# A change to a kernel

A Trainium2 kernel in raw Bass. Each change is traced through the code before it is run; then its result is given, and at the end why.

## The inputs

From the reference program:

~~~python
kernel_name = 'mk_lm_tower_d1_tok_ids1024_r4_df337a'
~~~

The reference program's inputs, by name, type and shape:

~~~text
x: int32 [8, 512]
L0_tok_weight: float32 [8000, 256]
L0_attn_w_aq: float32 [256, 8, 128]
L0_attn_w_ak: float32 [256, 8, 128]
L0_attn_w_av: float32 [256, 8, 128]
L0_attn_w_ao: float32 [8, 128, 256]
L0_ffn_Wr: float32 [256, 8]
L0_ffn_W1: float32 [8, 256, 1024]
L0_ffn_b1: float32 [8, 1024]
L0_ffn_W2: float32 [8, 1024, 256]
L0_ffn_b2: float32 [8, 256]
~~~

## The kernel

This version passes the check below. Parts that the changes do not touch are left out, as marked.

~~~python
import concourse.bass as bass
from concourse import mybir
from concourse.alu_op_type import AluOpType as ALU
from contextlib import ExitStack
F32 = mybir.dt.float32
F32R = mybir.dt.float32r
BF16 = mybir.dt.bfloat16
I32 = mybir.dt.int32
ACT = mybir.ActivationFunctionType
AX = mybir.AxisListType
P = 128
B, T, M = 8, 512, 256
H, D = 8, 128
VOCAB = 8000
N = B * T
TB = T // P
KT = M // P
NB = N // P
E, DI, TOPK = 8, 1024, 1024
EPS = 1e-5
ROWS = [(3, 0, 0, 0), (2, 1, 0, 512), (0, 1, 384, 896), (1, 0, 0, 1024)]
P_COL = {ib: col for ib, _, _, col in ROWS}
ROW_AT = {ib: k for k, (ib, _, _, _) in enumerate(ROWS)}
P_COLS = sum((ib + 1) * P for ib in range(TB))
PT_COL = {0: 0, 1: 512, 2: 896, 3: 1152}
T_FILLS = [([(2, 2), (2, 3), (3, 3)], 896), ([(0, 0), (0, 1), (0, 2), (0, 3)], 0),
           ([(1, 1), (1, 2), (1, 3)], 512)]
V_SLOT = {0: [0, 1], 1: [2], 2: [3], 3: [4], 4: [5], 5: [6], 6: [7], 7: []}
def build_attention(nc, a, ident, h2, x2, wr, shared):
    ctx = ExitStack()
    with ctx:
        def sb(name, shape, dt=F32):
            return ctx.enter_context(nc.sbuf_tensor(name, shape, dt))
        def sem(name):
            return ctx.enter_context(nc.semaphore(name))
# ... lines 36 to 47 left out
        mean_var = sb("mean_var", [P, TB, 2])
# ... lines 49 to 52 left out
        xT = [sb(f"xT_{p}", [P, KT, T], F32R) for p in ("hi", "lo")]
        q_cos, q_sin = sb("q_cos", [P, T]), sb("q_sin", [P, T])
        k_cos, k_sin = sb("k_cos", [P, T]), sb("k_sin", [P, T])
        qT = [sb(f"qT_{p}", [P, 2, T], F32R) for p in ("hi", "lo")]
        kT = [sb(f"kT_{p}", [P, 2, T], F32R) for p in ("hi", "lo")]
        v = [sb(f"v_{p}", [P, 2 * TB, 4 * D], F32R) for p in ("hi", "lo")]
        prob = sb("prob", [P, 2, P_COLS])
        mask_f = prob[:, 0, 0:P]
        row_min = sb("row_min", [P, 2, TB])
        row_sum = sb("row_sum", [P, 2, TB])
        row_inv = sb("row_inv", [P, 2, TB])
        pT = [sb(f"pT_{p}", [P, P_COLS], F32R) for p in ("hi", "lo")]
        oT = [sb(f"oT_{p}", [P, T], F32R) for p in ("hi", "lo")]
        bank = [ctx.enter_context(nc.psum_tensor(f"bank{i}", [P, 512], F32)) for i in range(8)]
        proj_ps, s_ps, r_ps = bank[0:2], bank[2:4], bank[6:8]
        o_ps, t_ps = bank[4], [bank[5], bank[4], bank[5]]
        names = """wq_in wk_in wv_in wo_in tables_in w_hi w_lo consts
            ids_in emb_in res_in stats_done aggr_done var_eps rstd_done xn_ready xt_tr xt_hi xt_lo
            q_proj k_proj v_proj q_rope k_rope q_add k_add q_hi k_hi q_lo k_lo v_hi v_lo
            s_done s_min exp_done inv_done norm_done t_done t_hi t_lo o_done o_hi o_lo
            out_done r_evac
            stats2_done aggr2_done var2_eps rstd2_done apart""".split()
        s = {n: sem(n) for n in names} | shared
        block = ctx.enter_context(nc.Block())
        def after(eng, name, count):
            if isinstance(count, int) and count <= 0:
                return
            eng.wait_ge(s[name], count)
        def alone(eng):
            eng.sem_inc(s["apart"], 1)
        def batches(eng, body):
            body(0, range(8), lambda h: h >= 0)
            with eng.Fori(1, B - 1) as b:
                body(b, range(8), lambda h: True)
            body(B - 1, range(11), lambda h: h < H)
        wsrc = {k: a[f"w{k}"].rearrange("(t p) n -> p t n", p=P) for k in "qkv"}
        wraw = {k: x2[:, 8 * i:8 * i + 8, :].rearrange("p (t g) m -> p t (g m)", t=KT)
                for i, k in enumerate("qkv")}
        wraw_o = x2[:, 24:32, :]
        out_b = a["out"].rearrange("(b p) m -> p b m", p=P)
        rows_b = a["rows"].rearrange("(b p) m -> p b m", p=P)
        @block.sync
        def _(sp):
            sp.dma_start(ids[:], a["ids"][0]).then_inc(s["ids_in"], 16)
            sp.dma_start(ident[:], a["ident"][:, :]).then_inc(s["tables_in"], 16)
            sp.dma_start(mask_f, a["mask"][:, :]).then_inc(s["tables_in"], 16)
            sp.dma_start(rope_k[:], a["rope"][:, :, :]).then_inc(s["tables_in"], 16)
            for k in "qkv":
                if k == "v":
                    sp.wait_ge(s["emb_in"], 16 * TB)
                sp.dma_start(wraw[k], wsrc[k]).then_inc(s[f"w{k}_in"], 16)
            sp.dma_start(wraw_o, a["wo"].rearrange("h d m -> d h m")).then_inc(s["wo_in"], 16)
            sp.dma_start(wr[:], a["wr"].rearrange("(t p) e -> p t e", p=P))\
                .then_inc(s["wr_in"], 16)
            def store_h2(b):
                after(sp, "r_evac", b + 1)
                sp.dma_start(out_b[:, bass.ds(b * TB, TB), :], h2[:]).then_inc(s["h2_out"], 16)
            def store_x2(b):
                after(sp, "x2_ready", TB * (b + 1))
                sp.dma_start(rows_b[:, bass.ds(b * TB, TB), 0:M], x2[:, bass.ds(b * TB, TB), :])\
                    .then_inc(s["x2_out"], 16)
            def body(b, slots, ok):
                if not (isinstance(b, int) and b == 0):
                    store_h2(b - 1)
                after(sp, "r_evac", b)
                after(sp, "emb_in", (b + 1) * 16 * TB)
                sp.dma_start(emb_res[:], emb[:]).then_inc(s["res_in"], 16)
                if len(slots) == H:
                    sp.dma_start(ids[:], a["ids"][b + 1]).then_inc(s["ids_in"], 16)
                if not (isinstance(b, int) and b == 0):
                    store_x2(b - 1)
            batches(sp, body)
            store_h2(B - 1)
        @block.gpsimd
        def _(pool):
            nc.gpsimd.memset(neg_half[:], -0.5).then_inc(s["consts"], 1)
            def gather(b, blocks):
                after(pool, "ids_in", (b + 1) * 16)
                after(pool, "res_in", b * 16)
# ... lines 132 to 174 left out
            def body(b, slots, ok):
                for h in slots:
                    n = b * H + h
                    live = ok(h) and h < H
                    if live:
                        add(b, h, "q")
                    if ok(h - 2):
                        after(pool, "inv_done", 2 * (n - 2) + 2)
                        norm(b, h - 2, [3])
                    if live:
                        low(b, h, "q")
                        add(b, h, "k")
                        low(b, h, "k")
                    if len(slots) == H and h in (3, 4, 5):
                        gather(b + 1, [h - 3])
                    if len(slots) == H and h == 6:
                        rsqrt(b + 1)
                    if ok(h - 1):
                        after(pool, "inv_done", 2 * (n - 1) + 1)
                        norm(b, h - 1, [0, 1, 2])
                    if len(slots) == H and h == 5:
                        gather(b + 1, [3])
                    if h == 4 and not (isinstance(b, int) and b == 0):
                        rsqrt2(b - 1)
            batches(pool, body)
        @block.scalar
        def _(act):
            def hi_of(out, in_, name):
                nc.scalar.activation(out, in_, ACT.Copy).then_inc(s[name], 1)
# ... lines 204 to 208 left out
            def xt(b):
                for kt in range(KT):
                    after(act, "xt_tr", KT * b + kt + 1)
                    hi_of(xT[0][:, kt, :], proj_ps[kt][:], "xt_hi")
            def exp(b, h, k):
                n = b * H + h
                ib, bk, pc, col = ROWS[k]
                w = (ib + 1) * P
                after(act, "s_min", TB * n + (1, 3, 3, 4)[k])
                after(act, "t_done", 3 * (n - 2) + 3)
                nc.scalar.activation(prob[:, h % 2, col:col + w], s_ps[bk][:, pc:pc + w], ACT.Exp,
                                     bias=row_min[:, h % 2, k:k + 1], scale=-1.0,
                                     accum_out=row_sum[:, h % 2, k:k + 1]).then_inc(s["exp_done"], 1)
# ... lines 222 to 236 left out
                after(act, "v_proj", 2 * TB * b + t + 1)
                after(act, "o_done", (b - 1) * H + 4 * (t // TB) + 4)
                hi_of(v[0][:, t, :], proj_ps[i][:], "v_hi")
            for k in "qk":
                act.wait_ge(s[f"w{k}_in"], 16)
                hi_of(w_qkv[k][0][:], wraw[k], "w_hi")
            xt(0)
# ... lines 244 to 275 left out
                        t_high(b, h - 2, 2)
                    if ok(h - 1):
                        exp(b, h - 1, 3)
            batches(act, body)
        @block.vector
        def _(dve):
            def low_of(out, in_, hi, name):
                nc.vector.tensor_tensor(out, in_, hi.bitcast(F32), ALU.subtract)\
                    .then_inc(s[name], 1)
            def stats_of(b, blocks):
                after(dve, "emb_in", (b + 1) * 16 * TB)
                for tb in blocks:
# ... lines 288 to 345 left out
            def aggregate2(b):
                after(dve, "stats2_done", 2 * b + 2)
                alone(dve)
                for tb in range(TB):
                    last = nc.vector.bn_aggr(mean_var2[:, tb, :], stats2[:, tb, :])
                last.then_inc(s["aggr2_done"], 1)
            def normalise2(b, blocks):
                after(dve, "rstd2_done", b + 1)
                if isinstance(b, int) and b == 0:
                    dve.wait_ge(s["w_lo"], 4)
                for tb in blocks:
                    nc.vector.tensor_scalar(
                        x2[:, bass.ds(b * TB + tb, 1), :].rearrange("p o m -> p (o m)"),
                        h2[:, tb, :], mean_var2[:, tb, 0:1], rstd2[:, tb:tb + 1],
                        ALU.subtract, ALU.mult).then_inc(s["x2_ready"], 1)
            def layernorm2(b, h, half):
                if isinstance(b, int) and b == 0 or h >= H:
# ... lines 363 to 435 left out
        def _(pe):
            PARTS = [(0, 0), (0, 1), (1, 0)]
# ... lines 438 to 451 left out
            def project(b, h, x):
                n = b * H + h
                ps = proj_ps[0 if x == "q" else 1]
                if h == 0:
                    after(pe, "xt_lo", KT * (b + 1))
                elif x == "q":
                    after(pe, "v_lo", 2 * TB * b + V_SLOT[h - 1][-1] + 1)
                elif h == 1:
                    after(pe, "v_lo", 2 * TB * b + 2)
                else:
                    after(pe, "k_rope", n)
                products(ps[:], [([w[:, kt, h * D:(h + 1) * D] for w in w_qkv[x]],
                                  [t[:, kt, :] for t in xT]) for kt in range(KT)])\
                    .then_inc(s[f"{x}_proj"], 1)
            def values(b, h, i):
# ... lines 467 to 521 left out
                                    stop=hh == H - 1 and ib % 2 == 1)
                if half:
                    last.then_inc(s["out_done"], 1)
            pe.wait_ge(s["tables_in"], 48)
            xt(0)
            def body(b, slots, ok):
                for h in slots:
                    n = b * H + h
                    live = ok(h) and h < H
                    if live:
                        if isinstance(b, int) and b == 0 and h == 0:
                            pe.wait_ge(s["w_lo"], 1)
                        project(b, h, "q")
                        if isinstance(b, int) and b == 0 and h == 0:
# ... lines 536 to 565 left out
                        scores(b, h - 1, [3])
                    if ok(h - 2):
                        turn(b, h - 2, 2)
            batches(pe, body)
LIST_A = 32
CH = TOPK // P
HALF = 512
DT = DI // P
ROW = M + E
def build_router(nc, a, ident, h2, x2, wr, score, score_rows, shared):
    ctx = ExitStack()
    with ctx:
        def sb(name, shape, dt=F32):
            return ctx.enter_context(nc.sbuf_tensor(name, shape, dt))
        NG = NB // TB
        xT = sb("r_xT", [P, 2, KT, TB * P])
        lT = sb("r_lT", [E, 2, TB * P])
        top = sb("r_top", [P, NB])
        total = sb("r_total", [P, NB])
        logit = sb("r_logit", [P, NB, E])
        stats, mean_var = sb("r_stats", [P, TB, 6]), sb("r_mean_var", [P, TB, 2])
        rstd, neg_half = sb("r_rstd", [P, TB]), sb("r_neg_half", [P, TB])
        x_ps = [[ctx.enter_context(nc.psum_tensor(f"rx{i}{kt}", [P, TB * P], F32))
                 for kt in range(KT)] for i in range(2)]
        lT_ps = [ctx.enter_context(nc.psum_tensor(f"r_lT_ps{i}", [E, TB * P], F32))
                 for i in range(2)]
        l_ps = ctx.enter_context(nc.psum_tensor("r_logits", [P, NB, E], F32))
        names = "r_tr r_copy0 r_copy1 r_logitsT r_lT r_logits_done r_step r_exp r_score r_const r_aggr r_eps r_rstd".split()
        s = {n: ctx.enter_context(nc.semaphore(n)) for n in names} | shared
        block = ctx.enter_context(nc.Block())
        @block.sync
        def _(sp):
            sp.wait_ge(s["x2_ready"], NB)
            sp.dma_start(a["rows"].rearrange("(b p) m -> p b m", p=P)[:, NB - TB:NB, 0:M],
                         x2[:, NB - TB:NB, :]).then_inc(s["x2_out"], 16)
            sp.wait_ge(s["r_score"], 1)
            sp.dma_start(a["rows"].rearrange("(b p) m -> p b m", p=P)[:, :, M:ROW],
                         score_rows[:]).then_inc(s["score_out"], 16)
            sp.wait_ge(s["h2_out"], 16 * B)
            sp.wait_ge(s["x2_out"], 16 * B)
        @block.gpsimd
        def _(pool):
            nc.gpsimd.memset(neg_half[:], -0.5).then_inc(s["r_const"], 1)
            pool.wait_ge(s["r_const"], 1)
            pool.wait_ge(s["r_aggr"], 1)
            nc.gpsimd.tensor_scalar(rstd[:], mean_var[:, :, 1], EPS, None, ALU.add)\
                .then_inc(s["r_eps"], 1)
            pool.wait_ge(s["r_eps"], 1)
            nc.gpsimd.tensor_tensor(rstd[:], rstd[:], neg_half[:], ALU.pow)\
                .then_inc(s["r_rstd"], 1)
        @block.vector
        def _(dve):
            step = [0]
            def chained(ins):
                step[0] += 1
                ins.then_inc(s["r_step"], 1)
                dve.wait_ge(s["r_step"], step[0])
            def copy_half(g):
                dve.wait_ge(s["r_tr"], 2 * g + 2)
                if g >= 2:
                    dve.wait_ge(s["r_logitsT"], g - 1)
                nc.vector.tensor_copy(xT[:, g % 2, 1, :], x_ps[g % 2][1][:])\
                    .then_inc(s["r_copy1"], 1)
            for tb in range(TB):
                last = nc.vector.bn_stats(stats[:, tb, :], h2[:, tb, :])
            chained(last)
            for tb in range(TB):
                last = nc.vector.bn_aggr(mean_var[:, tb, :], stats[:, tb, :])
            last.then_inc(s["r_aggr"], 1)
            for g in range(2):
                copy_half(g)
            dve.wait_ge(s["r_rstd"], 1)
            for tb in range(TB):
                nc.vector.tensor_scalar(x2[:, NB - TB + tb, :], h2[:, tb, :], mean_var[:, tb, 0:1],
                                        rstd[:, tb:tb + 1], ALU.subtract, ALU.mult)\
                    .then_inc(s["x2_ready"], 1)
            for g in range(2, NG):
                copy_half(g)
            dve.wait_ge(s["r_logits_done"], NG)
            chained(nc.vector.tensor_reduce(top[:], l_ps[:], AX.X, ALU.max))
            nc.vector.tensor_tensor(logit[:], l_ps[:], top[:].unsqueeze(2).to_broadcast([P, NB, E]),
                                    ALU.subtract).then_inc(s["r_exp"], 1)
            dve.wait_ge(s["r_exp"], 2)
            chained(nc.vector.tensor_reduce(total[:], logit[:], AX.X, ALU.add))
            chained(nc.vector.reciprocal(total[:], total[:]))
            nc.vector.tensor_tensor(score_rows[:], logit[:],
                                    total[:].unsqueeze(2).to_broadcast([P, NB, E]), ALU.mult)\
                .then_inc(s["r_score"], 1)
            nc.vector.tensor_tensor(score[:].rearrange("p e b -> p b e"), logit[:],
                                    total[:].unsqueeze(2).to_broadcast([P, NB, E]), ALU.mult)\
                .then_inc(s["r_score"], 1)
        @block.scalar
        def _(act):
            for g in range(NG + 1):
                if g < NG:
                    act.wait_ge(s["r_tr"], 2 * g + 1)
                    if g >= 2:
                        act.wait_ge(s["r_logitsT"], g - 1)
                    nc.scalar.activation(xT[:, g % 2, 0, :], x_ps[g % 2][0][:], ACT.Copy)\
                        .then_inc(s["r_copy0"], 1)
                if g >= 1:
                    u = g - 1
                    act.wait_ge(s["r_logitsT"], u + 1)
                    if u >= 2:
                        act.wait_ge(s["r_logits_done"], u - 1)
                    nc.scalar.activation(lT[:, u % 2, :], lT_ps[u % 2][:], ACT.Copy)\
                        .then_inc(s["r_lT"], 1)
            act.wait_ge(s["r_exp"], 1)
            nc.scalar.activation(logit[:], logit[:], ACT.Exp).then_inc(s["r_exp"], 1)
        @block.tensor
        def _(pe):
            pe.wait_ge(s["wr_in"], 16)
            for g in range(NG + 2):
                if g < NG:
                    pe.wait_ge(s["x2_ready"], TB * (g + 1))
                    for kt in range(KT):
                        if g >= 2:
                            pe.wait_ge(s[f"r_copy{kt}"], g - 1)
                        for tb in range(TB):
                            last = nc.tensor.transpose(x_ps[g % 2][kt][:, tb * P:(tb + 1) * P],
                                                       x2[:, TB * g + tb, kt * P:(kt + 1) * P],
                                                       ident[:])
                        last.then_inc(s["r_tr"], 1)
                if 1 <= g <= NG:
                    u = g - 1
                    if u >= 2:
                        pe.wait_ge(s["r_lT"], u - 1)
                    for kt in range(KT):
                        pe.wait_ge(s[f"r_copy{kt}"], u + 1)
                        last = nc.tensor.matmul(lT_ps[u % 2][:], wr[:, kt, :], xT[:, u % 2, kt, :],
                                                start=kt == 0, stop=kt == KT - 1)
                    last.then_inc(s["r_logitsT"], 1)
                if g >= 2:
                    u = g - 2
                    pe.wait_ge(s["r_lT"], u + 1)
                    for tb in range(TB):
                        last = nc.tensor.transpose(l_ps[:, TB * u + tb, :],
                                                   lT[:, u % 2, tb * P:(tb + 1) * P],
                                                   ident[0:E, 0:E])
                    last.then_inc(s["r_logits_done"], 1)
def build_experts(nc, a, ident, score, shared):
    ctx = ExitStack()
    with ctx:
        def sb(name, shape, dt=F32):
            return ctx.enter_context(nc.sbuf_tensor(name, shape, dt))
        def ps(name, shape=(P, 512)):
            return ctx.enter_context(nc.psum_tensor(name, list(shape), F32))
        groups_f, groups = sb("groups_f", [P, 2, P]), sb("groups", [P, 2, P], BF16)
        EH = 2
        scoreT = sb("scoreT", [P, EH, P])
        least = sb("least", [P, EH], I32)
# ... lines 717 to 741 left out
        list_tok = sb("list_tok", [LIST_A, LIST_A])
        list_f = sb("list_f", [LIST_A, LIST_A])
        tokens = [sb(f"tokens{i}", [P, CH], I32) for i in range(2)]
        raw1, raw2 = sb("raw1", [P, KT, DI]), sb("raw2", [P, DT, M])
        w1 = [[sb(f"w1_{i}{p}", [P, KT, DI], F32R) for p in ("hi", "lo")] for i in range(2)]
        w2 = [[sb(f"w2_{i}{p}", [P, DT, M], F32R) for p in ("hi", "lo")] for i in range(2)]
        b1_rows = sb("b1_rows", [E * DT, P])
        b1 = sb("b1", [P, E * DT])
        b1_e = [sb(f"b1_e{i}", [P, DT]) for i in range(2)]
        b2 = sb("b2", [P, E, M])
        got = [sb(f"got{i}", [P, CH, ROW]) for i in range(2)]
        gate = [sb(f"gate{i}", [P, CH]) for i in range(2)]
        xT = [[sb(f"e_xT{i}{p}", [P, KT, TOPK], F32R) for p in ("hi", "lo")] for i in range(2)]
# ... lines 755 to 757 left out
        up_ps = [ps("up0"), ps("up1")]
        y_ps = [[ps("y00"), ps("y01")], [ps("y10"), ps("y11")]]
        x_ps, l_ps = ps("x_ps"), ps("l_ps")
        names = """c_in b2_in c_const c_step counted totalled marked ranked turned b1_tr b1_ready
            raw_in w_hi2 w_lo2 up_done down_done h_hi h_lo e_xt_tr e_xt_hi e_xt_lo hot_ready listed
            tok_ready rows_in0 rows_in1 gate_ready y_b2 y_gated added0 added1 l_chain e_apart""".split()
        s = {n: ctx.enter_context(nc.semaphore(n)) for n in names} | shared
        block = ctx.enter_context(nc.Block())
        def after(eng, name, count):
            if isinstance(count, int) and count <= 0:
                return
            eng.wait_ge(s[name], count)
        def alone(eng):
            eng.sem_inc(s["e_apart"], 1)
        STEPS = 2 * DT
        RING = 4
        ITERATIONS = 15
        LAG = 2
# ... lines 776 to 783 left out
        def wide(x):
            return x.unsqueeze(2).to_broadcast([P, E, NB])
        @block.sync
        def _(sp):
            sp.dma_start(groups_f[:], a["groups"][:, :, :]).then_inc(s["c_in"], 16)
            sp.dma_start(b1_rows[:], a["b1"].rearrange("e (t p) -> (e t) p", p=P))\
                .then_inc(s["c_in"], 16)
            sp.dma_start(b2[:], a["b2"].rearrange("(o e) m -> o e m", o=1).to_broadcast([P, E, M]))\
                .then_inc(s["b2_in"], 16)
            def load(e):
                after(sp, "w_lo2", 2 * e)
                sp.dma_start(raw1[:], a["w1"][e].rearrange("(t p) n -> p t n", p=P))\
                    .then_inc(s["raw_in"], 16)
                sp.dma_start(raw2[:], a["w2"][e].rearrange("(t p) m -> p t m", p=P))\
                    .then_inc(s["raw_in"], 16)
            load(0)
            experts(sp, lambda e, i, more: load(e + 1) if more else None)
            for half in range(2):
                sp.wait_ge(s[f"added{half}"], 16 * TB * E)
        @block.gpsimd
        def _(pool):
            nc.gpsimd.iota(iota_i[:], [[1, LIST_A]], base=0, channel_multiplier=0)\
                .then_inc(s["c_const"], 1)
            nc.gpsimd.iota(blk_i[:], [[1, NB]], base=0, channel_multiplier=0)\
                .then_inc(s["c_const"], 1)
# ... lines 809 to 846 left out
            def body(e, i, more):
                if not (isinstance(e, int) and e == 0):
                    add(e - 1, 1 - i, 1)
                if more:
                    gather(e + 1, 1 - i)
                add(e, i, 0)
# ... lines 853 to 857 left out
            def chained(ins):
                step[0] += 1
                ins.then_inc(s["c_step"], 1)
                dve.wait_ge(s["c_step"], step[0])
# ... lines 862 to 870 left out
            nc.vector.tensor_copy(b1[:], l_ps[:, 0:E * DT]).then_inc(s["b1_ready"], 1)
# ... lines 872 to 1013 left out
            def body(e, i, more):
                for t in range(STEPS):
                    k = e * STEPS + t
                    if more and t >= 12:
                        xt_low(e + 1, 1 - i, t - 12)
                    if more and t == 15:
                        gates(e + 1, 1 - i)
                    if isinstance(e, int) and e == 0 and t in (3, 4):
                        xt_low(0, 0, t - 1)
                    if isinstance(e, int) and e == 0 and t == 4:
                        gates(0, 0)
                    after(dve, "h_hi", k + 1)
                    low(hT[1][:, t % RING, :], hid[:, t % 2, :],
                        hT[0][:, t % RING, :], "h_lo")
                    if t == LAG and not (isinstance(e, int) and e == 0):
                        results(e - 1, 1)
                    if t == DT + LAG:
                        results(e, 0)
                    if more:
                        if t == 0:
                            one_hots(e + 1)
                        if t == 5:
                            write_list(e + 1, 1 - i)
                            first_bias(e + 1, 1 - i)
                        if t in (6, 8):
                            split_weights(e + 1, 1 - i, (t - 6) // 2)
# ... lines 1040 to 1043 left out
            def hi_of(out, in_, name):
                nc.scalar.activation(out, in_, ACT.Copy).then_inc(s[name], 1)
# ... lines 1046 to 1059 left out
            def body(e, i, more):
                after(act, "b1_ready", e + 2)
                for t in range(STEPS):
                    k = e * STEPS + t
                    if more and t >= 12:
                        xt_high(e + 1, 1 - i, t - 12)
                    if isinstance(e, int) and e == 0 and t in (3, 4):
                        xt_high(0, 0, t - 1)
                    bias = b1_e[i][:, t % DT:t % DT + 1]
                    after(act, "up_done", k + 1)
                    after(act, "h_lo", k - 1)
                    nc.scalar.activation(hid[:, t % 2, :], up_ps[t % 2][:], ACT.Gelu, bias=bias)
                    after(act, "down_done", k - (RING - 1))
                    nc.scalar.activation(hT[0][:, t % RING, :], up_ps[t % 2][:], ACT.Gelu,
                                         bias=bias).then_inc(s["h_hi"], 1)
                    if more:
                        if t in (5, 7):
                            split_weights(e + 1, 1 - i, (t - 5) // 2)
            experts(act, body)
        @block.tensor
        def _(pe):
            PARTS = [(0, 0), (0, 1), (1, 0)]
# ... lines 1082 to 1148 left out
            def body(e, i, more):
                for t in range(STEPS):
                    if t == 0:
                        after(pe, "e_xt_lo", 4 * e + 2)
                        after(pe, "w_lo2", 2 * e + 2)
                    if t == DT:
                        after(pe, "e_xt_lo", 4 * e + 4)
                    up(e, i, t)
                    if t >= LAG:
                        down(e, i, t - LAG)
                    elif not (isinstance(e, int) and e == 0):
                        down(e - 1, 1 - i, STEPS + t - LAG)
                    if more and t == 2:
                        write_list(e + 1)
                    if more and 11 <= t < 15:
                        turn(e + 1, 1 - i, t - 11)
                    if isinstance(e, int) and e == 0 and t in (2, 3):
                        turn(0, 0, t)
# ... lines 1167 to 1169 left out
def build(nc, a):
    ctx = ExitStack()
    with ctx:
        def sb(name, shape):
            return ctx.enter_context(nc.sbuf_tensor(name, shape, F32))
        score, score_rows = sb("score", [P, E, NB]), sb("score_rows", [P, NB, E])
        ident = sb("ident", [P, P])
        shared = {n: ctx.enter_context(nc.semaphore(n))
                  for n in "wr_in x2_ready h2_out x2_out score_out".split()}
        with (nc.sbuf_tensor("x2", [P, NB, M], F32) as x2, nc.sbuf_tensor("h2", [P, TB, M], F32) as h2,
              nc.sbuf_tensor("wr", [P, KT, E], F32) as wr):
            build_attention(nc, a, ident, h2, x2, wr, shared)
            build_router(nc, a, ident, h2, x2, wr, score, score_rows, shared)
        build_experts(nc, a, ident, score, shared)
def kernel(x, L0_tok_weight, L0_attn_w_aq, L0_attn_w_ak, L0_attn_w_av, L0_attn_w_ao,
           L0_ffn_Wr, L0_ffn_W1, L0_ffn_b1, L0_ffn_W2, L0_ffn_b2):
    import numpy as np
# ... lines 1187 to 1208 left out
    a = {k: nc.dram_tensor(f"in_{k}", v.shape, mybir.dt.from_np(v.dtype), kind="ExternalInput").ap()
         for k, v in arrays.items()}
    a["out"] = nc.dram_tensor("out_0", (N, M), F32, kind="ExternalOutput").ap()
    a["rows"] = nc.dram_tensor("routed_rows", (N, ROW), F32, kind="Internal").ap()
# ... lines 1213 to 1216 left out
~~~

## The check

Each version is built for the chip and then run in the instruction-level simulator with its race detector on. The run must end, and the outputs must be finite and agree with the reference within bounds. A version can fail by a data race, a semaphore race, a deadlock, NaN or inf, wrong values, a read of memory that it has not written, or a refusal by the build. The simulator fills memory that was never written with NaN and refuses most reads of bytes that still belong to an earlier tile. The race detector takes semaphore waits and drains, with what follows from them, as order. Queue order serves between TensorE's matmuls and transposes, except in the row-tile case below; on another engine it does not order a compute instruction's write after an earlier compute instruction's read, whatever the distance. It also counts as data races, when nothing orders them, two engines on one PSUM bank and 32-partition quadrant, reads included; two matmuls from different row tiles of one tiling mode into one bank and quadrant; and two Pool instructions in which different Q7 cores both read or both write the same 16 partitions, the cores being counted from each operand's start partition. A wait on an engine's compute instruction covers its earlier compute instructions. Most reads of SBUF or PSUM bytes last written under another tensor's name are refused, padding included.

## Change 1, to the kernel above

~~~diff
--- before.py
+++ after.py
@@ -26,7 +26,7 @@
 T_FILLS = [([(2, 2), (2, 3), (3, 3)], 896), ([(0, 0), (0, 1), (0, 2), (0, 3)], 0),
            ([(1, 1), (1, 2), (1, 3)], 512)]
 V_SLOT = {0: [0, 1], 1: [2], 2: [3], 3: [4], 4: [5], 5: [6], 6: [7], 7: []}
-def build_attention(nc, a, ident, h2, x2, wr, shared):
+def build_attention(nc, a, ident, h2, x2_pair, x2, x2T, wr, logit, early, shared):
     ctx = ExitStack()
     with ctx:
         def sb(name, shape, dt=F32):
@@ -57,7 +57,7 @@
         kT = [sb(f"kT_{p}", [P, 2, T], F32R) for p in ("hi", "lo")]
         v = [sb(f"v_{p}", [P, 2 * TB, 4 * D], F32R) for p in ("hi", "lo")]
         prob = sb("prob", [P, 2, P_COLS])
-        mask_f = prob[:, 0, 0:P]
+        mask_f = k_cos[:, 0:P]
         row_min = sb("row_min", [P, 2, TB])
         row_sum = sb("row_sum", [P, 2, TB])
         row_inv = sb("row_inv", [P, 2, TB])
@@ -66,12 +66,13 @@
         bank = [ctx.enter_context(nc.psum_tensor(f"bank{i}", [P, 512], F32)) for i in range(8)]
         proj_ps, s_ps, r_ps = bank[0:2], bank[2:4], bank[6:8]
         o_ps, t_ps = bank[4], [bank[5], bank[4], bank[5]]
+        l_ps = proj_ps[1][:, 0:TB * E]
         names = """wq_in wk_in wv_in wo_in tables_in w_hi w_lo consts
             ids_in emb_in res_in stats_done aggr_done var_eps rstd_done xn_ready xt_tr xt_hi xt_lo
             q_proj k_proj v_proj q_rope k_rope q_add k_add q_hi k_hi q_lo k_lo v_hi v_lo
             s_done s_min exp_done inv_done norm_done t_done t_hi t_lo o_done o_hi o_lo
             out_done r_evac
-            stats2_done aggr2_done var2_eps rstd2_done apart""".split()
+            stats2_done aggr2_done var2_eps rstd2_done apart x2_tr x2_copied l_done l_kept""".split()
         s = {n: sem(n) for n in names} | shared
         block = ctx.enter_context(nc.Block())
         def after(eng, name, count):
@@ -82,13 +83,16 @@
             eng.sem_inc(s["apart"], 1)
         def batches(eng, body):
             body(0, range(8), lambda h: h >= 0)
-            with eng.Fori(1, B - 1) as b:
+            body(1, range(8), lambda h: True)
+            with eng.Fori(2, B - 1) as b:
                 body(b, range(8), lambda h: True)
             body(B - 1, range(11), lambda h: h < H)
         wsrc = {k: a[f"w{k}"].rearrange("(t p) n -> p t n", p=P) for k in "qkv"}
-        wraw = {k: x2[:, 8 * i:8 * i + 8, :].rearrange("p (t g) m -> p t (g m)", t=KT)
-                for i, k in enumerate("qkv")}
-        wraw_o = x2[:, 24:32, :]
+        wraw = {"q": early["raw1"][:],
+                "k": early["raw2"][:].rearrange("p (t g) m -> p t (g m)", t=KT),
+                "v": x2_pair[:].rearrange("p t n -> p (t n)").rearrange("p (t n) -> p t n", t=KT)}
+        wraw_o = prob[:].rearrange("p i c -> p (i c)")[:, 0:H * M]\
+            .rearrange("p (h m) -> p h m", h=H)
         out_b = a["out"].rearrange("(b p) m -> p b m", p=P)
         rows_b = a["rows"].rearrange("(b p) m -> p b m", p=P)
         @block.sync
@@ -104,13 +108,15 @@
             sp.dma_start(wraw_o, a["wo"].rearrange("h d m -> d h m")).then_inc(s["wo_in"], 16)
             sp.dma_start(wr[:], a["wr"].rearrange("(t p) e -> p t e", p=P))\
                 .then_inc(s["wr_in"], 16)
+            sp.dma_start(early["groups_f"][:], a["groups"][:, :, :]).then_inc(s["c_in"], 16)
+            sp.dma_start(early["b1_rows"][:], a["b1"].rearrange("e (t p) -> (e t) p", p=P))\
+                .then_inc(s["c_in"], 16)
             def store_h2(b):
                 after(sp, "r_evac", b + 1)
                 sp.dma_start(out_b[:, bass.ds(b * TB, TB), :], h2[:]).then_inc(s["h2_out"], 16)
             def store_x2(b):
                 after(sp, "x2_ready", TB * (b + 1))
-                sp.dma_start(rows_b[:, bass.ds(b * TB, TB), 0:M], x2[:, bass.ds(b * TB, TB), :])\
-                    .then_inc(s["x2_out"], 16)
+                sp.dma_start(rows_b[:, bass.ds(b * TB, TB), 0:M], x2).then_inc(s["x2_out"], 16)
             def body(b, slots, ok):
                 if not (isinstance(b, int) and b == 0):
                     store_h2(b - 1)
@@ -122,6 +128,10 @@
                 if not (isinstance(b, int) and b == 0):
                     store_x2(b - 1)
             batches(sp, body)
+            sp.dma_start(early["raw1"][:], a["w1"][0].rearrange("(t p) n -> p t n", p=P))\
+                .then_inc(s["raw_in"], 16)
+            sp.dma_start(early["raw2"][:], a["w2"][0].rearrange("(t p) m -> p t m", p=P))\
+                .then_inc(s["raw_in"], 16)
             store_h2(B - 1)
         @block.gpsimd
         def _(pool):
@@ -214,6 +224,8 @@
                 n = b * H + h
                 ib, bk, pc, col = ROWS[k]
                 w = (ib + 1) * P
+                if isinstance(b, int) and b == 0 and h == 0 and k == 0:
+                    act.wait_ge(s["w_lo"], 4)
                 after(act, "s_min", TB * n + (1, 3, 3, 4)[k])
                 after(act, "t_done", 3 * (n - 2) + 3)
                 nc.scalar.activation(prob[:, h % 2, col:col + w], s_ps[bk][:, pc:pc + w], ACT.Exp,
@@ -237,6 +249,15 @@
                 after(act, "v_proj", 2 * TB * b + t + 1)
                 after(act, "o_done", (b - 1) * H + 4 * (t // TB) + 4)
                 hi_of(v[0][:, t, :], proj_ps[i][:], "v_hi")
+            def x2_copy(b, kt):
+                after(act, "x2_tr", KT * b + kt + 1)
+                nc.scalar.activation(x2T[:, kt, :], proj_ps[1][:], ACT.Copy)\
+                    .then_inc(s["x2_copied"], 1)
+            def keep_logits(b):
+                after(act, "l_done", b + 1)
+                nc.scalar.activation(
+                    logit[:, bass.ds(b * TB, TB), :],
+                    l_ps.rearrange("p (t e) -> p t e", e=E), ACT.Copy).then_inc(s["l_kept"], 1)
             for k in "qk":
                 act.wait_ge(s[f"w{k}_in"], 16)
                 hi_of(w_qkv[k][0][:], wraw[k], "w_hi")
@@ -276,6 +297,10 @@
                         t_high(b, h - 2, 2)
                     if ok(h - 1):
                         exp(b, h - 1, 3)
+                    if h in (5, 6) and not (isinstance(b, int) and b == 0):
+                        x2_copy(b - 1, h - 5)
+                    if h == 7 and not (isinstance(b, int) and b == 0):
+                        keep_logits(b - 1)
             batches(act, body)
         @block.vector
         def _(dve):
@@ -351,11 +376,11 @@
                 last.then_inc(s["aggr2_done"], 1)
             def normalise2(b, blocks):
                 after(dve, "rstd2_done", b + 1)
-                if isinstance(b, int) and b == 0:
-                    dve.wait_ge(s["w_lo"], 4)
+                after(dve, "x2_out", 16 * b)
+                after(dve, "x2_tr", KT * b)
                 for tb in blocks:
                     nc.vector.tensor_scalar(
-                        x2[:, bass.ds(b * TB + tb, 1), :].rearrange("p o m -> p (o m)"),
+                        x2[:, tb, :],
                         h2[:, tb, :], mean_var2[:, tb, 0:1], rstd2[:, tb:tb + 1],
                         ALU.subtract, ALU.mult).then_inc(s["x2_ready"], 1)
             def layernorm2(b, h, half):
@@ -454,12 +479,16 @@
                 ps = proj_ps[0 if x == "q" else 1]
                 if h == 0:
                     after(pe, "xt_lo", KT * (b + 1))
+                    if x == "k" and not (isinstance(b, int) and b < 2):
+                        after(pe, "l_kept", b - 1)
                 elif x == "q":
                     after(pe, "v_lo", 2 * TB * b + V_SLOT[h - 1][-1] + 1)
                 elif h == 1:
                     after(pe, "v_lo", 2 * TB * b + 2)
                 else:
                     after(pe, "k_rope", n)
+                    if h in (6, 7) and not (isinstance(b, int) and b == 0):
+                        after(pe, "x2_copied", KT * (b - 1) + h - 5)
                 products(ps[:], [([w[:, kt, h * D:(h + 1) * D] for w in w_qkv[x]],
                                   [t[:, kt, :] for t in xT]) for kt in range(KT)])\
                     .then_inc(s[f"{x}_proj"], 1)
@@ -522,7 +551,26 @@
                                     stop=hh == H - 1 and ib % 2 == 1)
                 if half:
                     last.then_inc(s["out_done"], 1)
+            def x2_turn(b, kt, n):
+                after(pe, "x2_ready", TB * (b + 1))
+                after(pe, "k_rope", n + 1)
+                for tb in range(TB):
+                    last = nc.tensor.transpose(proj_ps[1][:, tb * P:(tb + 1) * P],
+                                               x2[:, tb, kt * P:(kt + 1) * P], ident[:])
+                last.then_inc(s["x2_tr"], 1)
+            def logits(b, live_xt):
+                after(pe, "x2_copied", KT * (b + 1))
+                if live_xt:
+                    after(pe, "xt_lo", KT * (b + 3))
+                for tb in range(TB):
+                    for kt in range(KT):
+                        last = nc.tensor.matmul(l_ps[:, tb * E:(tb + 1) * E],
+                                                x2T[:, kt, tb * P:(tb + 1) * P], wr[:, kt, :],
+                                                start=tb == 0 and kt == 0,
+                                                stop=tb == TB - 1 and kt == KT - 1)
+                last.then_inc(s["l_done"], 1)
             pe.wait_ge(s["tables_in"], 48)
+            pe.wait_ge(s["wr_in"], 16)
             xt(0)
             def body(b, slots, ok):
                 for h in slots:
@@ -566,41 +614,38 @@
                         scores(b, h - 1, [3])
                     if ok(h - 2):
                         turn(b, h - 2, 2)
+                    if h in (5, 6) and not (isinstance(b, int) and b == 0):
+                        x2_turn(b - 1, h - 5, n)
+                    if h == 7 and not (isinstance(b, int) and b == 0):
+                        logits(b - 1, len(slots) == H)
             batches(pe, body)
 LIST_A = 32
 CH = TOPK // P
 HALF = 512
 DT = DI // P
 ROW = M + E
-def build_router(nc, a, ident, h2, x2, wr, score, score_rows, shared):
+def build_router(nc, a, ident, h2, x2, x2T, wr, logit, score, score_rows, shared):
     ctx = ExitStack()
     with ctx:
         def sb(name, shape, dt=F32):
             return ctx.enter_context(nc.sbuf_tensor(name, shape, dt))
-        NG = NB // TB
-        xT = sb("r_xT", [P, 2, KT, TB * P])
-        lT = sb("r_lT", [E, 2, TB * P])
+        OLD = NB - TB
         top = sb("r_top", [P, NB])
         total = sb("r_total", [P, NB])
-        logit = sb("r_logit", [P, NB, E])
         stats, mean_var = sb("r_stats", [P, TB, 6]), sb("r_mean_var", [P, TB, 2])
         rstd, neg_half = sb("r_rstd", [P, TB]), sb("r_neg_half", [P, TB])
-        x_ps = [[ctx.enter_context(nc.psum_tensor(f"rx{i}{kt}", [P, TB * P], F32))
-                 for kt in range(KT)] for i in range(2)]
-        lT_ps = [ctx.enter_context(nc.psum_tensor(f"r_lT_ps{i}", [E, TB * P], F32))
-                 for i in range(2)]
-        l_ps = ctx.enter_context(nc.psum_tensor("r_logits", [P, NB, E], F32))
-        names = "r_tr r_copy0 r_copy1 r_logitsT r_lT r_logits_done r_step r_exp r_score r_const r_aggr r_eps r_rstd".split()
+        x_ps = [ctx.enter_context(nc.psum_tensor(f"rx{kt}", [P, TB * P], F32)) for kt in range(KT)]
+        l_ps = ctx.enter_context(nc.psum_tensor("r_logits", [P, TB, E], F32))
+        names = "r_tr r_copy0 r_copy1 r_logits_done r_step r_sub r_exp r_score r_const r_aggr r_eps r_rstd".split()
         s = {n: ctx.enter_context(nc.semaphore(n)) for n in names} | shared
         block = ctx.enter_context(nc.Block())
+        rows_b = a["rows"].rearrange("(b p) m -> p b m", p=P)
         @block.sync
         def _(sp):
             sp.wait_ge(s["x2_ready"], NB)
-            sp.dma_start(a["rows"].rearrange("(b p) m -> p b m", p=P)[:, NB - TB:NB, 0:M],
-                         x2[:, NB - TB:NB, :]).then_inc(s["x2_out"], 16)
-            sp.wait_ge(s["r_score"], 1)
-            sp.dma_start(a["rows"].rearrange("(b p) m -> p b m", p=P)[:, :, M:ROW],
-                         score_rows[:]).then_inc(s["score_out"], 16)
+            sp.dma_start(rows_b[:, OLD:NB, 0:M], x2).then_inc(s["x2_out"], 16)
+            sp.wait_ge(s["r_score"], 4)
+            sp.dma_start(rows_b[:, :, M:ROW], score_rows[:]).then_inc(s["score_out"], 16)
             sp.wait_ge(s["h2_out"], 16 * B)
             sp.wait_ge(s["x2_out"], 16 * B)
         @block.gpsimd
@@ -620,97 +665,77 @@
                 step[0] += 1
                 ins.then_inc(s["r_step"], 1)
                 dve.wait_ge(s["r_step"], step[0])
-            def copy_half(g):
-                dve.wait_ge(s["r_tr"], 2 * g + 2)
-                if g >= 2:
-                    dve.wait_ge(s["r_logitsT"], g - 1)
-                nc.vector.tensor_copy(xT[:, g % 2, 1, :], x_ps[g % 2][1][:])\
-                    .then_inc(s["r_copy1"], 1)
+            def below_top(blocks, src):
+                n = blocks.stop - blocks.start
+                chained(nc.vector.tensor_reduce(top[:, blocks], src, AX.X, ALU.max))
+                nc.vector.tensor_tensor(logit[:, blocks, :], src,
+                                        top[:, blocks].unsqueeze(2).to_broadcast([P, n, E]),
+                                        ALU.subtract).then_inc(s["r_sub"], 1)
+            def shares(blocks, k):
+                n = blocks.stop - blocks.start
+                dve.wait_ge(s["r_exp"], k)
+                chained(nc.vector.tensor_reduce(total[:, blocks], logit[:, blocks, :], AX.X, ALU.add))
+                chained(nc.vector.reciprocal(total[:, blocks], total[:, blocks]))
+                over = total[:, blocks].unsqueeze(2).to_broadcast([P, n, E])
+                nc.vector.tensor_tensor(score_rows[:, blocks, :], logit[:, blocks, :], over,
+                                        ALU.mult).then_inc(s["r_score"], 1)
+                nc.vector.tensor_tensor(score[:, :, blocks].rearrange("p e b -> p b e"),
+                                        logit[:, blocks, :], over, ALU.mult)\
+                    .then_inc(s["r_score"], 1)
+            old, new = slice(0, OLD), slice(OLD, NB)
             for tb in range(TB):
                 last = nc.vector.bn_stats(stats[:, tb, :], h2[:, tb, :])
             chained(last)
             for tb in range(TB):
                 last = nc.vector.bn_aggr(mean_var[:, tb, :], stats[:, tb, :])
             last.then_inc(s["r_aggr"], 1)
-            for g in range(2):
-                copy_half(g)
+            below_top(old, logit[:, old, :])
             dve.wait_ge(s["r_rstd"], 1)
             for tb in range(TB):
-                nc.vector.tensor_scalar(x2[:, NB - TB + tb, :], h2[:, tb, :], mean_var[:, tb, 0:1],
+                nc.vector.tensor_scalar(x2[:, tb, :], h2[:, tb, :], mean_var[:, tb, 0:1],
                                         rstd[:, tb:tb + 1], ALU.subtract, ALU.mult)\
                     .then_inc(s["x2_ready"], 1)
-            for g in range(2, NG):
-                copy_half(g)
-            dve.wait_ge(s["r_logits_done"], NG)
-            chained(nc.vector.tensor_reduce(top[:], l_ps[:], AX.X, ALU.max))
-            nc.vector.tensor_tensor(logit[:], l_ps[:], top[:].unsqueeze(2).to_broadcast([P, NB, E]),
-                                    ALU.subtract).then_inc(s["r_exp"], 1)
-            dve.wait_ge(s["r_exp"], 2)
-            chained(nc.vector.tensor_reduce(total[:], logit[:], AX.X, ALU.add))
-            chained(nc.vector.reciprocal(total[:], total[:]))
-            nc.vector.tensor_tensor(score_rows[:], logit[:],
-                                    total[:].unsqueeze(2).to_broadcast([P, NB, E]), ALU.mult)\
-                .then_inc(s["r_score"], 1)
-            nc.vector.tensor_tensor(score[:].rearrange("p e b -> p b e"), logit[:],
-                                    total[:].unsqueeze(2).to_broadcast([P, NB, E]), ALU.mult)\
-                .then_inc(s["r_score"], 1)
+            shares(old, 1)
+            dve.wait_ge(s["r_tr"], 2)
+            nc.vector.tensor_copy(x2T[:, 1, :], x_ps[1][:]).then_inc(s["r_copy1"], 1)
+            dve.wait_ge(s["r_logits_done"], 1)
+            below_top(new, l_ps[:])
+            shares(new, 2)
         @block.scalar
         def _(act):
-            for g in range(NG + 1):
-                if g < NG:
-                    act.wait_ge(s["r_tr"], 2 * g + 1)
-                    if g >= 2:
-                        act.wait_ge(s["r_logitsT"], g - 1)
-                    nc.scalar.activation(xT[:, g % 2, 0, :], x_ps[g % 2][0][:], ACT.Copy)\
-                        .then_inc(s["r_copy0"], 1)
-                if g >= 1:
-                    u = g - 1
-                    act.wait_ge(s["r_logitsT"], u + 1)
-                    if u >= 2:
-                        act.wait_ge(s["r_logits_done"], u - 1)
-                    nc.scalar.activation(lT[:, u % 2, :], lT_ps[u % 2][:], ACT.Copy)\
-                        .then_inc(s["r_lT"], 1)
-            act.wait_ge(s["r_exp"], 1)
-            nc.scalar.activation(logit[:], logit[:], ACT.Exp).then_inc(s["r_exp"], 1)
+            act.wait_ge(s["r_sub"], 1)
+            nc.scalar.activation(logit[:, 0:OLD, :], logit[:, 0:OLD, :], ACT.Exp)\
+                .then_inc(s["r_exp"], 1)
+            act.wait_ge(s["r_tr"], 1)
+            nc.scalar.activation(x2T[:, 0, :], x_ps[0][:], ACT.Copy).then_inc(s["r_copy0"], 1)
+            act.wait_ge(s["r_sub"], 2)
+            nc.scalar.activation(logit[:, OLD:NB, :], logit[:, OLD:NB, :], ACT.Exp)\
+                .then_inc(s["r_exp"], 1)
         @block.tensor
         def _(pe):
-            pe.wait_ge(s["wr_in"], 16)
-            for g in range(NG + 2):
-                if g < NG:
-                    pe.wait_ge(s["x2_ready"], TB * (g + 1))
-                    for kt in range(KT):
-                        if g >= 2:
-                            pe.wait_ge(s[f"r_copy{kt}"], g - 1)
-                        for tb in range(TB):
-                            last = nc.tensor.transpose(x_ps[g % 2][kt][:, tb * P:(tb + 1) * P],
-                                                       x2[:, TB * g + tb, kt * P:(kt + 1) * P],
-                                                       ident[:])
-                        last.then_inc(s["r_tr"], 1)
-                if 1 <= g <= NG:
-                    u = g - 1
-                    if u >= 2:
-                        pe.wait_ge(s["r_lT"], u - 1)
-                    for kt in range(KT):
-                        pe.wait_ge(s[f"r_copy{kt}"], u + 1)
-                        last = nc.tensor.matmul(lT_ps[u % 2][:], wr[:, kt, :], xT[:, u % 2, kt, :],
-                                                start=kt == 0, stop=kt == KT - 1)
-                    last.then_inc(s["r_logitsT"], 1)
-                if g >= 2:
-                    u = g - 2
-                    pe.wait_ge(s["r_lT"], u + 1)
-                    for tb in range(TB):
-                        last = nc.tensor.transpose(l_ps[:, TB * u + tb, :],
-                                                   lT[:, u % 2, tb * P:(tb + 1) * P],
-                                                   ident[0:E, 0:E])
-                    last.then_inc(s["r_logits_done"], 1)
-def build_experts(nc, a, ident, score, shared):
+            pe.wait_ge(s["x2_ready"], NB)
+            for kt in range(KT):
+                for tb in range(TB):
+                    last = nc.tensor.transpose(x_ps[kt][:, tb * P:(tb + 1) * P],
+                                               x2[:, tb, kt * P:(kt + 1) * P], ident[:])
+                last.then_inc(s["r_tr"], 1)
+            for kt in range(KT):
+                pe.wait_ge(s[f"r_copy{kt}"], 1)
+            for tb in range(TB):
+                for kt in range(KT):
+                    last = nc.tensor.matmul(l_ps[:, tb, :], x2T[:, kt, tb * P:(tb + 1) * P],
+                                            wr[:, kt, :], start=tb == 0 and kt == 0,
+                                            stop=tb == TB - 1 and kt == KT - 1)
+            last.then_inc(s["r_logits_done"], 1)
+def build_experts(nc, a, ident, score, early, shared):
     ctx = ExitStack()
     with ctx:
         def sb(name, shape, dt=F32):
             return ctx.enter_context(nc.sbuf_tensor(name, shape, dt))
         def ps(name, shape=(P, 512)):
             return ctx.enter_context(nc.psum_tensor(name, list(shape), F32))
-        groups_f, groups = sb("groups_f", [P, 2, P]), sb("groups", [P, 2, P], BF16)
+        groups_f, b1_rows, raw1, raw2 = (early[n] for n in ("groups_f", "b1_rows", "raw1", "raw2"))
+        groups = sb("groups", [P, 2, P], BF16)
         EH = 2
         scoreT = sb("scoreT", [P, EH, P])
         least = sb("least", [P, EH], I32)
@@ -742,10 +767,8 @@
         list_tok = sb("list_tok", [LIST_A, LIST_A])
         list_f = sb("list_f", [LIST_A, LIST_A])
         tokens = [sb(f"tokens{i}", [P, CH], I32) for i in range(2)]
-        raw1, raw2 = sb("raw1", [P, KT, DI]), sb("raw2", [P, DT, M])
         w1 = [[sb(f"w1_{i}{p}", [P, KT, DI], F32R) for p in ("hi", "lo")] for i in range(2)]
         w2 = [[sb(f"w2_{i}{p}", [P, DT, M], F32R) for p in ("hi", "lo")] for i in range(2)]
-        b1_rows = sb("b1_rows", [E * DT, P])
         b1 = sb("b1", [P, E * DT])
         b1_e = [sb(f"b1_e{i}", [P, DT]) for i in range(2)]
         b2 = sb("b2", [P, E, M])
@@ -758,8 +781,8 @@
         up_ps = [ps("up0"), ps("up1")]
         y_ps = [[ps("y00"), ps("y01")], [ps("y10"), ps("y11")]]
         x_ps, l_ps = ps("x_ps"), ps("l_ps")
-        names = """c_in b2_in c_const c_step counted totalled marked ranked turned b1_tr b1_ready
-            raw_in w_hi2 w_lo2 up_done down_done h_hi h_lo e_xt_tr e_xt_hi e_xt_lo hot_ready listed
+        names = """b2_in c_const c_step counted totalled marked ranked turned b1_tr b1_ready
+            w_hi2 w_lo2 up_done down_done h_hi h_lo e_xt_tr e_xt_hi e_xt_lo hot_ready listed
             tok_ready rows_in0 rows_in1 gate_ready y_b2 y_gated added0 added1 l_chain e_apart""".split()
         s = {n: ctx.enter_context(nc.semaphore(n)) for n in names} | shared
         block = ctx.enter_context(nc.Block())
@@ -785,9 +808,6 @@
             return x.unsqueeze(2).to_broadcast([P, E, NB])
         @block.sync
         def _(sp):
-            sp.dma_start(groups_f[:], a["groups"][:, :, :]).then_inc(s["c_in"], 16)
-            sp.dma_start(b1_rows[:], a["b1"].rearrange("e (t p) -> (e t) p", p=P))\
-                .then_inc(s["c_in"], 16)
             sp.dma_start(b2[:], a["b2"].rearrange("(o e) m -> o e m", o=1).to_broadcast([P, E, M]))\
                 .then_inc(s["b2_in"], 16)
             def load(e):
@@ -796,7 +816,6 @@
                     .then_inc(s["raw_in"], 16)
                 sp.dma_start(raw2[:], a["w2"][e].rearrange("(t p) m -> p t m", p=P))\
                     .then_inc(s["raw_in"], 16)
-            load(0)
             experts(sp, lambda e, i, more: load(e + 1) if more else None)
             for half in range(2):
                 sp.wait_ge(s[f"added{half}"], 16 * TB * E)
@@ -1174,13 +1193,18 @@
             return ctx.enter_context(nc.sbuf_tensor(name, shape, F32))
         score, score_rows = sb("score", [P, E, NB]), sb("score_rows", [P, NB, E])
         ident = sb("ident", [P, P])
+        early = {"groups_f": sb("groups_f", [P, 2, P]), "b1_rows": sb("b1_rows", [E * DT, P]),
+                 "raw1": sb("raw1", [P, KT, DI]), "raw2": sb("raw2", [P, DT, M])}
         shared = {n: ctx.enter_context(nc.semaphore(n))
-                  for n in "wr_in x2_ready h2_out x2_out score_out".split()}
-        with (nc.sbuf_tensor("x2", [P, NB, M], F32) as x2, nc.sbuf_tensor("h2", [P, TB, M], F32) as h2,
-              nc.sbuf_tensor("wr", [P, KT, E], F32) as wr):
-            build_attention(nc, a, ident, h2, x2, wr, shared)
-            build_router(nc, a, ident, h2, x2, wr, score, score_rows, shared)
-        build_experts(nc, a, ident, score, shared)
+                  for n in "wr_in c_in raw_in x2_ready h2_out x2_out score_out".split()}
+        with (nc.sbuf_tensor("x2", [P, 2, TB * M], F32) as x2_pair,
+              nc.sbuf_tensor("h2", [P, TB, M], F32) as h2, nc.sbuf_tensor("wr", [P, KT, E], F32) as wr,
+              nc.sbuf_tensor("logit", [P, NB, E], F32) as logit):
+            x2 = x2_pair[:, 0, :].rearrange("p (t m) -> p t m", m=M)
+            x2T = x2_pair[:, 1, :].rearrange("p (t n) -> p t n", t=KT)
+            build_attention(nc, a, ident, h2, x2_pair, x2, x2T, wr, logit, early, shared)
+            build_router(nc, a, ident, h2, x2, x2T, wr, logit, score, score_rows, shared)
+        build_experts(nc, a, ident, score, early, shared)
 def kernel(x, L0_tok_weight, L0_attn_w_aq, L0_attn_w_ak, L0_attn_w_av, L0_attn_w_ao,
            L0_ffn_Wr, L0_ffn_W1, L0_ffn_b1, L0_ffn_W2, L0_ffn_b2):
     import numpy as np
~~~

### Trace

1. Hunks in order.
- `build_attention` takes `x2_pair, x2, x2T, logit, early`.
- `mask_f` moves from `prob` to `k_cos`.
- `l_ps` is 32 columns of `proj_ps[1]`. New semaphores are `x2_tr x2_copied l_done l_kept`.
- `batches` peels b=1, and the loop runs 2..6.
- Raw weights move: q to raw1, k to raw2, v to `x2_pair`, o to `prob`.
- sync loads groups and b1 early. `store_x2` stores the single 4-block `x2`. raw1/raw2 are loaded before `store_h2(B - 1)`.
- scalar: exp(0,0,0) waits `w_lo` 4. `x2_copy` and `keep_logits` are added in slots 5, 6, 7.
- vector: `normalise2` drops `w_lo`, adds `x2_out` and `x2_tr` waits, and writes `x2[:, tb, :]`.
- tensor: `x2_turn` and `logits` on `proj_ps[1]`, extra waits in `project`, and a `wr_in` wait.
- Router: handles only the last batch, and writes the same `x2`, `x2T`, `logit`, `x_ps`, `l_ps`.
- Experts: early buffers and shared `c_in`, `raw_in`; `load(0)` is gone.
- `build`: x2 shrinks from 32 KiB to an 8 KiB pair; `logit` and `early` are added.

2. Space. Attention gains 1 KiB groups_f, 0.5 KiB b1_rows, 8 KiB raw1, 8 KiB raw2 and 1 KiB logit. It loses 24 KiB of x2. The sum is a decrease, and the expert phase holds the same buffers as before.

3. Raw weight shapes. wq is [256, 1024] viewed [128, 2, 1024], equal to raw1. raw2 is [128, 8, 256], viewed with g=4 as [128, 2, 1024]. `x2_pair` holds 2048 elements, split in two as 2 x 1024. `wraw_o` takes 8·256 = 2048 of prob's 2·1280 = 2560. All fit.

4. Does exp overwrite raw wo in `prob`? The first write waits `act.wait_ge(s["w_lo"], 4)`. Whether scalar's own w_hi for o is issued before that wait lies in left-out lines, so a deadlock there can be neither shown nor excluded.

5. The mask in `k_cos`: its reader and the first rope write are left out. The old place in `prob` would have collided with raw wo, so the move fits the rest. Not decidable further.

6. raw v in `x2_pair`: normalise2(0) no longer waits w_lo. It waits `rstd2_done` 1, which depends on stats of h2 for batch 0, and h2 comes from the output matmuls that use the wo parts. The wait for those parts is left out. Numerically they cannot be right before w_lo 4, so this is probably ordered.

7. Bank 1, middle trip b=3. In slot 5, `x2_turn(2, 0, 29)` waits x2_ready 12 and k_rope 30, which covers k of head 5. The copy raises x2_copied to 5. In slot 6, project k waits `KT * (b - 1) + h - 5` = 5. Slot 6's copy gives 6, and slot 7 waits 6. `logits(2, True)` waits x2_copied 6 and xt_lo 10, which is xt of batch 4. In batch 4, k at head 0 waits l_kept 3, and keep_logits(0..2) makes 3. Counts agree. In batch 1, `b < 2` skips the wait, and no logits exist yet.

8. Last trip b=7: `logits(6, False)` waits x2_copied 14 and no xt_lo. Is k head 7 in bank 1 already read by rope? No printed wait asks for k_rope 64. `scores(b, h - 1, [3])` in the same slot may wait on a vector instruction issued after that rope, but those lines are left out. Possible hazard, not proven.

9. logits flags: `start=tb == 0 and kt == 0` clears the bank's bits once. Each other tb's first matmul finds its columns clear and overwrites, and kt=1 adds. The Trainium skill's PSUM page gives this idiom for disjoint columns. Operands: x2T [128 x 128] stationary and wr [128 x 8] moving, giving [tokens, E]. Legal and correctly oriented.

10. x2 as one buffer: write after DMA read. In attention, normalise2(b) waits `after(dve, "x2_out", 16 * b)`. For b=1 that is 16, which store_x2(0) provides. For b=6 it is 96, covering stores 0..5. There is one store in flight at a time, so the counts are exact. No cycle: sync issues store_x2(b-1) in body b, after x2_ready 4b. The tensor reads are covered by `after(dve, "x2_tr", KT * b)`.

11. Who covers store_x2(6)? Sync issues it in body(7), and its completion raises x2_out to 112. Next on sync come the raw1 and raw2 loads and store_h2(7), and none waits for x2_out. normalise2 for batch 7 does not run in attention; the router does it. Router vector in order: bn_stats of h2, chained on r_step; bn_aggr; `below_top(old, ...)`; `dve.wait_ge(s["r_rstd"], 1)`; then `nc.vector.tensor_scalar(x2[:, tb, :], ...)`. There is no wait for x2_out 112. r_rstd comes from pool, which waits r_const, r_aggr and r_eps, and none of these carries x2_out.

12. Could another order reach it? Sync in the router first waits x2_ready 32, which is after the vector write. It waits `x2_out` 16·8 only at the end. Before the change the router wrote blocks 28..31, while store_x2(6) read blocks 24..27, so no wait was needed. Now both are the same 4 blocks.

13. Does the block boundary close it? The engines meet there, but issue of a DMA is not its landing. The DMA page of the Trainium skill says the order an author has is the completion semaphore, once the full increment has arrived. The kernel itself waits on h2_out and x2_out explicitly before releasing buffers. A wait on h2_out 112 for the earlier store_h2(6) says nothing of the later store_x2(6), and neither would raw_in. So the DMA's read of x2 and the router's vector write are unordered.

14. raw1/raw2 reload: their readers ended with w_lo, long before r_evac 7, on which sync has waited. The expert phase's load(1) waits w_lo2 2, and raw_in totals are unchanged. groups_f and b1_rows are written under their own names. These hold.

15. Router rest: x2T[:,0] is written by scalar after r_tr 1. The earlier readers, logits(6), finished by l_done 7, which scalar waited on for keep_logits(6). x2T[:,1] by vector follows the block meeting. `logit[old]` is complete through l_kept 7 on scalar and that same meeting. r_score reaches 4 and the score_rows store waits 4; both increments of `shares(old)` precede those of `shares(new)`. r_sub 1 and 2 match the exps, and r_exp 1 and 2 match the shares. `below_top(new)` reads one PSUM tensor input. Sound.

16. Weighing. Step 11 stands on fully printed router lines: the batch-6 store reads x2 with no completion wait before the batch-7 normalisation writes it. In time the store likely lands long before, so values would look right, but the race detector needs order. Steps 4 and 5 rest on unseen lines, and step 8 would also be a data race. The forecast is a data race on x2.

Verdict before the run: it fails with a data race (chance of passing: 14 in 100).

### Result

The version failed with a data race.

~~~text
RaceCondition: Single-core race (core 0)
WRITE(x2) without proper synchronization with prior op READ(x2) that updates x2_out to 112, but this WRITE only waited on x2_out >= 96. The prior op is SDMA packets on HWDGE queue of SP (qSPDynamicHW) engines 0,1,2,3,4,5,6,7,8,9,10,11,12,13,14,15 (#39 on engine 0).
Prior Instruction I-120 :  SP DMACopy wait:S[x2_ready]>=28 out=[dt.float32@routed_rows_set+811008:[[264, 128], [33792, 4], [1, 256]]] in=[dt.float32@x2_set:[[2048, 128], [256, 4], [1, 256]]] queue=qSPDynamicHW mode=Copy oob_is_err=True cce_op=AluOpType.bypass single_packet=False ant_dge_precooked=True  update:S[x2_out]+=16
Current Instruction I-6613 : DVE TensorScalarPtr wait:S[r_rstd]>=1 out=[dt.float32@x2_set:[[2048, 128], [1, 256]]] in=[dt.float32@h2_set:[[1024, 128], [1, 256]], dt.float32@r_mean_var_set:[[8, 128], [1, 1]], dt.float32@r_rstd_set:[[4, 128], [1, 1]]] op0=AluOpType.subtract reverse0=False op1=AluOpType.mult reverse1=False apply_transpose=False is_tensor_scalar_addr=False is_scalar_tensor_tensor=False is_tensor_tensor_scan=False negate_second_output=False  update:S[x2_ready]++1
~~~

## Trying a fix

Step 11 found this fault: I-120 is `store_x2(6)`, raising x2_out to 112, and I-6613 is the router's first `tensor_scalar` into `x2`, whose engine has waited only for 96. The router needs a wait for 112 before that loop, where batch 7 reuses the four blocks.

~~~diff
--- before.py
+++ after.py
@@ -692,4 +692,5 @@
             below_top(old, logit[:, old, :])
             dve.wait_ge(s["r_rstd"], 1)
+            dve.wait_ge(s["x2_out"], 16 * (B - 1))
             for tb in range(TB):
                 nc.vector.tensor_scalar(x2[:, tb, :], h2[:, tb, :], mean_var[:, tb, 0:1],
~~~

Seven attention stores give 7 * 16 = 112, so the wait covers the DMA read. The eighth store is issued after x2_ready 32, hence after this wait, so neither a deadlock nor an uncounted increment can arise. No buffer is added. The rest of the router and the expert phase ran past no check of the simulator yet; a fault hidden there is the main risk, though the printed router waits look complete. Chance of passing: 86 in 100.

The patched version passed the check.

The pass confirms that the wait for 112 orders batch 6's store before the router's write, on the simulator only, since the patched version was not run on a chip. The patch cures the fault and adds no more order than the reuse of `x2` needs; it gives up no part of the change. A wait by sync for the same count after `store_h2(B - 1)` would likely serve too, through the block meeting, but was not run.

## Why change 1 failed

The deciding rule rests on the Trainium skill's DMA page: a DMA is known to be done with its buffer when its full completion increment has arrived. Its reads are also covered by the full completion of a later DMA whose packets follow on the same rings. The block meeting and `r_rstd` carry neither. Before the change separate blocks of `x2` protected the router's write. The hazard therefore exists on a chip too. The store is issued during batch 7, with later work in between, so whether it would ever be late enough to send wrong rows is not run.

The trace in hindsight. Steps 11 and 12 decided it, and they hold. Step 13 is right that the block meeting does not order the read, but its remark that `raw_in` would say nothing of `store_x2(6)` is false. The raw loads follow that store on the same queue, both sides have 128 partitions outermost and so use all 16 engines, and within one ring a later packet's write comes after an earlier packet's read. A wait for `raw_in` at its full 32 would therefore have covered the read of `x2`, but the router has no such wait. Step 1 is wrong that the router handles only the last batch: `below_top(old, ...)` and `shares(old, 1)` handle the other 28 blocks, and its `x_ps` and `l_ps` are PSUM tensors of its own. The recount agrees with step 10's 96, step 12's blocks 24..27, step 7's 12, 30, 5, 6 and 10, and step 2's decrease (18.5 KiB gained, 24 lost).

Steps 4, 5, 6 and 8 rested on left-out lines. The patched version adds one vector wait inside the router, so its pass settles them for the simulator: no deadlock over `w_lo`, and no reported clash over the mask, raw v or the k of head 7 in bank 1. Step 16's remark that the store likely lands long before is a guess about timing, not run.

To carry over. When a buffer that held every batch is cut to one batch and `sync` stores it by DMA, list each compute instruction that writes it in every later block, the peeled last batch included, and check that it is ordered after the previous batch's store has read the buffer: by the store's full completion count, or by that of a later DMA that follows it on every ring it uses, waited for by the writer or by an engine whose order reaches it.
